# A change to a kernel

A Trainium2 kernel in raw Bass. Each change is traced through the code before it is run; then its result is given, and at the end why.

## The inputs

The reference program's inputs, by name, type and shape:

~~~text
L0_attn_x: float32 [8, 1024, 128]
L0_attn_A_log: float32 [128, 16]
L0_attn_D_param: float32 [128]
L0_attn_Wd: float32 [128, 128]
L0_attn_bd: float32 [128]
L0_attn_WB: float32 [128, 16]
L0_attn_bB: float32 [16]
L0_attn_WC: float32 [128, 16]
L0_attn_bC: float32 [16]
L0_attn_Wr: float32 [128, 4]
L0_attn_br: float32 [4]
L0_attn_up_w: float32 [4, 128, 512]
L0_attn_up_b: float32 [4, 512]
L0_attn_down_w: float32 [4, 512, 128]
L0_attn_down_b: float32 [4, 128]
L0_attn_ln_w: float32 [128]
L0_attn_ln_b: float32 [128]
L0_ffn_w_gate: int32 [384, 128]
L0_ffn_w_up: int32 [384, 128]
L0_ffn_w_down: int32 [128, 384]
~~~

## The kernel

This version passes the check below. Parts that the changes do not touch are left out, as marked.

~~~python
from contextlib import ExitStack
import numpy as np
import concourse.bass as bass
from concourse import mybir
F32 = mybir.dt.float32
F32R = mybir.dt.float32r
BF16 = mybir.dt.bfloat16
I32 = mybir.dt.int32
U32 = mybir.dt.uint32
ALU = mybir.AluOpType
ACT = mybir.ActivationFunctionType
X = mybir.AxisListType.X
NB, L, D = 8, 1024, 128
S = 16
E, F = 4, 512
NF = F // 128
H = 384
NH = H // 128
HALF = 512
NJ = HALF // 128
EPS = 1e-5
INV127 = 1.0 / 127.0
CLIP_B, CLIP_H = 2.0, 100.0
SAFE_B, SAFE_H = 1.98, 90.0
NDECAY, NSTATE, NPROD, NC, NW = 6, 3, 3, 3, 3
ROWS = 128
MAX_BLOCKS = L // ROWS + E - 1
W_DOWN, W_UPB = F, 2 * F
W_COLS = 2 * F + NF
WARM = 26
EXP_LN = "natural_log_exp_and_others"
FIRST, LATE = 8, 9
SETUP = 21
class Chunk:
    def __init__(self, n, b, t0, w, before):
        self.n, self.b, self.t0, self.w = n, b, t0, w
        self.follows = t0 > 0
        self.tiles = w // ROWS
        self.halves = max(1, w // HALF)
        self.hw = min(w, HALF)
        self.hj = self.hw // ROWS
        self.blocks = self.tiles + E - 1
        self.groups = [(k, min(k + 4, self.blocks)) for k in range(0, self.blocks, 4)]
        p = before
        self.tiles0 = p.tiles0 + p.tiles if p else 0
        self.halves0 = p.halves0 + p.halves if p else 0
        self.twos0 = p.twos0 + S * (p.halves == 2) if p else 0
        self.blocks0 = p.blocks0 + p.blocks if p else 0
        self.groups0 = p.groups0 + len(p.groups) if p else 0
        self.with_half = [(p.with_half[c] + (p.halves > c)) if p else 0 for c in range(2)]
        self.with_group = [(p.with_group[g] + (len(p.groups) > g)) if p else 0 for g in range(3)]
CHUNKS = []
for _b in range(NB):
    for _t, _w in [(0, L)]:
        CHUNKS.append(Chunk(len(CHUNKS), _b, _t, _w, CHUNKS[-1] if CHUNKS else None))
NCH = len(CHUNKS)
PE_ORDER = [
# ... lines 58 to 69 left out
    (-2, "x_turn", 1), (-1, "up", 6), (-1, "down", 5), (-2, "x_rest", 1), (0, "add", 11), (-2, "ff_up", 1, 0),
    (-2, "ff_up", 1, 1), (-1, "down", 6), (-1, "up", 7), (-2, "ff_up", 1, 2), (0, "spread", 14, 0),
    (1, "b_spread", 1), (-2, "ff_up", 1, 3), (-2, "ff_up", 1, 4), (0, "spread", 14, 1), (-1, "down", 7),
    (-2, "ff_up", 1, 5), (-1, "up", 8), (-2, "ff_down", 1), (-2, "ff_part", 1, 0), (-2, "ff_part", 1, 1),
    (0, "spread", 15, 0), (-2, "ff_part", 1, 2), (-1, "down", 8), (0, "spread", 15, 1), (-1, "up", 9), (-1, "up", 10),
    (-1, "down", 9), (0, "add", 12), (1, "spread", 0, 0), (1, "spread", 0, 1), (-1, "down", 10), (0, "add", 13),
    (0, "add", 14), (0, "add", 15), (1, "spread", 1, 0), (1, "spread", 1, 1), (2, "z"),
]
ACT_ORDER = [
    (-2, "silu", 7), (-3, "gate", 1, 2), (-2, "result", 7), (-2, "silu", 8), (-2, "result", 8), (-2, "silu", 9),
    (-2, "silu", 10), (-2, "result", 9), (0, "decay", 0), (-2, "result", 10), (-3, "norm", 1, 2), (0, "decay", 1),
    (-1, "y_copy"), (0, "decay", 2), (-1, "yT_copy"), (0, "decay", 3), (0, "decay", 4), (1, "z_copy"), (1, "bc_copy"),
    (0, "decay", 5), (1, "softplus"), (0, "decay", 6), (0, "decay", 7), (-2, "norm", 0, 1), (-2, "x_high", 0),
    (0, "decay", 8), (-2, "x_low", 0), (0, "decay", 9), (-2, "gate", 0, 0), (-2, "gate", 0, 1), (-2, "gate", 0, 2),
    (-1, "router_exp"), (0, "decay", 10), (0, "decay", 11), (-1, "sort_copy", 0), (0, "decay", 12), (-1, "silu", 0),
    (1, "bc_mid"), (-1, "silu", 1), (-1, "result", 0), (-1, "silu", 2), (-1, "sort_copy", 1), (-1, "result", 1),
    (-1, "sort_copy", 2), (1, "widen"), (1, "x_scaled"), (-1, "silu", 3), (-1, "result", 2), (0, "decay", 13),
    (0, "decay", 14), (-2, "norm", 1, 1), (0, "decay", 15), (-1, "result", 3), (-1, "silu", 4), (-2, "norm", 0, 2),
    (-1, "silu", 5), (-1, "result", 4), (-2, "x_high", 1), (-1, "silu", 6), (-2, "x_low", 1), (-1, "result", 5),
    (-2, "gate", 1, 0), (-2, "gate", 1, 1), (-1, "result", 6),
]
DVE_ORDER = [
    (0, "scan", 8), (0, "scan_rest", 8), (-2, "ff_mul", 0, 0), (-2, "ff_mul", 0, 1), (1, "b_max"), (0, "scan", 9), (0, "scan_rest", 9), (-2, "ff_mul", 0, 2),
    (0, "scan", 10), (0, "scan_rest", 10), (-2, "affine", 1), (-2, "stats", 1, 1), (-2, "aggr", 1, 1), (0, "scan", 11), (0, "scan_rest", 11), (1, "bound", 0),
    (-2, "stats", 0, 2), (-2, "aggr", 0, 2), (0, "scan", 12), (0, "scan_rest", 12), (0, "scan", 13), (0, "scan_rest", 13), (1, "dx"), (1, "bound", 1), (1, "over"),
    (-2, "ff_mul", 1, 0), (-2, "ff_mul", 1, 1), (-1, "router_pick"), (-2, "ff_mul", 1, 2), (0, "scan", 14), (0, "scan_rest", 14),
    (1, "flag"), (-2, "stats", 1, 2), (-2, "aggr", 1, 2), (0, "scan", 15), (0, "scan_rest", 15), (1, "scan", 0), (1, "scan_rest", 0), (1, "scan", 1), (1, "scan_rest", 1), (1, "scan", 2), (1, "scan_rest", 2),
    (0, "router_shift"), (1, "scan", 3), (1, "scan_rest", 3), (0, "slots"), (-1, "combine", 0), (1, "scan", 4), (1, "scan_rest", 4), (-1, "stats", 0, 0), (-1, "aggr", 0, 0),
    (1, "scan", 5), (1, "scan_rest", 5), (-1, "centre", 0), (1, "scan", 6), (1, "scan_rest", 6), (-1, "affine", 0), (-1, "stats", 0, 1), (-1, "aggr", 0, 1), (1, "scan", 7), (1, "scan_rest", 7),
    (-1, "combine", 1), (-1, "stats", 1, 0), (-1, "aggr", 1, 0), (-1, "centre", 1), (2, "delta"),
]
POOL_ORDER = [
    (-1, "prod", 12), (-1, "prod", 13), (-1, "prod", 14), (-3, "rstd", 1, 2), (-1, "prod", 15), (0, "prod", 0),
    (-2, "gather", 0), (-2, "gather", 1), (-2, "gather", 2), (0, "prod", 1), (-2, "gather", 3), (-2, "gather", 4),
    (0, "prod", 2), (-1, "scatter", 0), (0, "prod", 3), (-1, "scatter", 1), (0, "prod", 4), (-2, "x_shift", 1),
    (-2, "gather", 5), (-2, "gather", 6), (-2, "rstd", 0, 0), (-1, "scatter", 2), (-2, "gather", 7),
    (-1, "scatter", 3), (-2, "rstd", 0, 1), (-1, "scatter", 4), (0, "prod", 5), (-1, "scatter", 5),
    (-1, "scatter", 6), (-1, "scatter", 7), (-2, "rstd", 1, 0), (0, "prod", 6), (0, "prod", 7), (1, "bc_rest"),
    (0, "prod", 8), (0, "prod", 9), (1, "bound_input"), (-2, "rstd", 1, 1), (0, "prod", 10), (-1, "x_shift", 0),
    (-2, "rstd", 0, 2), (0, "prod", 11),
]
SP_ORDER = [
    (-2, "c", 4), (-3, "weights", 0), (-3, "weights", 1), (-3, "weights", 2), (-2, "c", 5), (-2, "c", 6),
    (-2, "c", 7), (-3, "rows"), (-2, "c", 8), (-2, "c", 9), (-2, "c", 10), (-3, "weights", 3), (-3, "x"),
    (-3, "weights", 4), (-3, "weights", 5), (-2, "c", 11), (-2, "c", 12), (-3, "weights", 6), (-2, "c", 13),
    (-3, "weights", 7), (-3, "weights", 8), (-2, "c", 14), (-3, "weights", 9), (-1, "over"), (-3, "store", 0),
    (-3, "weights", 10), (-2, "c", 15), (-1, "c", 0), (-1, "c", 1), (0, "xT"), (-3, "store", 1), (-3, "store", 2),
    (-1, "c", 2), (-1, "c", 3),
]
PE_FIRST = [
]
ACT_FIRST = [
]
DVE_FIRST = [
]
POOL_FIRST = [
]
SP_FIRST = [
]
PE_LAST = [
    (-1, "warm"), (-1, "x_turn", 0), (-1, "x_rest", 0), (-1, "ff_up", 0, 0), (-1, "ff_up", 0, 1), (-1, "ff_up", 0, 2),
    (-1, "ff_up", 0, 3), (-1, "ff_up", 0, 4), (-1, "ff_down", 0), (-1, "ff_up", 0, 5), (-1, "ff_part", 0, 0),
    (-1, "ff_part", 0, 1), (-1, "ff_part", 0, 2), (-1, "x_turn", 1), (-1, "x_rest", 1), (-1, "ff_up", 1, 0),
    (-1, "ff_up", 1, 1), (-1, "ff_up", 1, 2), (-1, "ff_up", 1, 3), (-1, "ff_down", 1), (-1, "ff_up", 1, 4),
    (-1, "ff_up", 1, 5), (-1, "ff_part", 1, 0), (-1, "ff_part", 1, 1), (-1, "ff_part", 1, 2),
]
ACT_LAST = [
# ... lines 137 to 142 left out
DVE_LAST = [
    (-1, "affine", 1), (-1, "stats", 1, 1), (-1, "aggr", 1, 1), (-1, "ff_mul", 0, 0), (-1, "ff_mul", 0, 1), (-1, "ff_mul", 0, 2),
    (-1, "ff_mul", 1, 0), (-1, "ff_mul", 1, 1), (-1, "ff_mul", 1, 2), (-1, "stats", 0, 2), (-1, "aggr", 0, 2), (-1, "stats", 1, 2), (-1, "aggr", 1, 2),
]
POOL_LAST = [
    (-1, "x_shift", 1), (-2, "rstd", 1, 2), (-1, "gather", 0), (-1, "gather", 1), (-1, "gather", 2),
    (-1, "gather", 3), (-1, "gather", 4), (-1, "gather", 5), (-1, "rstd", 0, 0), (-1, "gather", 6), (-1, "gather", 7),
    (-1, "rstd", 0, 1), (-1, "rstd", 1, 0), (-1, "rstd", 1, 1), (-1, "rstd", 0, 2), (-1, "rstd", 1, 2),
]
SP_LAST = [
# ... lines 153 to 161 left out
def ff_bank(c, h):
    return "T" if c.n == NCH - 1 and h == 1 else "D"
def banks_of(c, task):
    name = task[0]
# ... lines 166 to 196 left out
def iterations():
    ahead = [t[0] for order in (PE_ORDER, ACT_ORDER, DVE_ORDER, POOL_ORDER, SP_ORDER) for t in order]
    return range(-max(ahead), NCH - min(ahead))
def tasks(first, order, last):
    own = {tuple(t) for t in first} | {(NCH + k, *task) for k, *task in last}
    for n, *task in first:
        yield (CHUNKS[n], *task)
    for i in iterations():
        for ahead, *task in order:
            if 0 <= i + ahead < NCH and exists(CHUNKS[i + ahead], task) and (i + ahead, *task) not in own:
                yield (CHUNKS[i + ahead], *task)
    for k, *task in last:
        yield (CHUNKS[NCH + k], *task)
def count_fills():
    number, so_far = {}, {}
    for c, *task in tasks(PE_FIRST, PE_ORDER, PE_LAST):
        if task[0] not in ("spread", "skip", "add", "ff_part", "warm"):
            for b in banks_of(c, task):
                so_far[b] = so_far.get(b, 0) + 1
                number[b, c.n, tuple(task)] = so_far[b]
    return number
FILLS = count_fills()
def fills(bank, c, task):
    return FILLS[bank, c.n, tuple(task)]
def ssm_moe_ffn_kernel(nc, xT, x, a_log, d_param, wd, bd, wbc, bbc, wr, br, w_pack, biases, aux,
                       ln_w, ln_b, wg, wu, wdn, ident_c, sel_c, rev_c, out):
    ctx = ExitStack()
    with ctx:
        def sb(name, shape, dt=F32):
            return ctx.enter_context(nc.sbuf_tensor(name, shape, dt))
        def pb(name, shape, dt=F32):
            return ctx.enter_context(nc.psum_tensor(name, shape, dt))
        def sem(name):
            return ctx.enter_context(nc.semaphore(name))
# ... lines 231 to 239 left out
        bd_sb = sb("bd_sb", [D, 1])
# ... lines 241 to 261 left out
        xT_sb = sb("xT_sb", [D, 2, L])
        zb = sb("zb", [D, L])
        sp = sb("sp", [D, L])
# ... lines 265 to 267 left out
        delta = sb("delta", [D, 2, L])
        dx = sb("dx", [D, 2, L])
# ... lines 270 to 275 left out
        over = sb("over", [D, 4])
# ... lines 277 to 283 left out
        prod = sb("prod", [D, NPROD, L])
# ... lines 285 to 314 left out
        rstd = sb("rstd", [128, 2, NJ])
        minus_mean = sb("minus_mean", [128, 2, NJ])
        shift = sb("shift", [128, 2, NJ])
        c_rows = nc.dram_tensor("c_rows", (2, S, L), F32, kind="Internal").ap()
        rows_in = nc.dram_tensor("rows_in", (MAX_BLOCKS * ROWS, D), F32, kind="Internal").ap()
        rows_out = nc.dram_tensor("rows_out", (MAX_BLOCKS * ROWS, D), F32, kind="Internal").ap()
        psB = pb("psB", [D, L])
        psY = pb("psY", [128, 2 * NJ, D])
        bank = {n: pb("ps" + n, [128, HALF]) for n in ("U0", "U1", "D", "T")}
# ... lines 324 to 333 left out
        xT_in = [sem(f"xT_in{k}") for k in range(2)]
# ... lines 335 to 340 left out
        softplus_steps = sem("softplus_steps")
        delta_ready = sem("delta_ready")
        dx_ready = sem("dx_ready")
# ... lines 344 to 350 left out
        decay_ready = sem("decay_ready")
        inp_ready = sem("inp_ready")
# ... lines 353 to 387 left out
        def wait(eng, s, value):
            if value > 0:
                eng.wait_ge(s, value)
        def tokens(t, c, h):
            return t[:, h * HALF:h * HALF + c.hw]
        block = ctx.enter_context(nc.Block())
        @block.sync
        def _(sp_):
            def load_c(c, s):
                g = S * c.n + s
                if s == 0:
                    sp_.wait_ge(c_stored, 16 * (c.n + 1))
                wait(sp_, prod_ready, g - NC + 1)
                sp_.dma_start(c_wide[:, g % NC, 0:c.w], c_rows[c.n % 2, s:s + 1, 0:c.w].to_broadcast([D, c.w])
                              ).then_inc(c_in[g % NC], 16)
            def run(c, name, *args):
# ... lines 404 to 411 left out
                if name == "xT" and n > 0:
                    wait(sp_, state_ready, S * (c.n - 1))
                    wait(sp_, x_abs_ready, c.n - 1)
                    wait(sp_, skip_summed, c.n - 1)
                    wait(sp_, dx_ready, c.n - 1)
                    sp_.dma_start(xT_sb[:, c.n % 2, 0:c.w], xT[c.b][:, c.t0:c.t0 + c.w]).then_inc(xT_in[c.n % 2], 16)
                if name == "over":
                    sp_.wait_ge(flag_steps, 2 * n + 1)
                    sp_.dma_start(over_row[:, :], over[:, :]).then_inc(over_in, 16)
                if name == "weights":
                    (k,) = args
# ... lines 423 to 445 left out
            first = CHUNKS[0]
            sp_.dma_start(xT_sb[:, 0, 0:first.w], xT[0][:, 0:first.w]).then_inc(xT_in[0], 16)
            for dst, src in (
                (wd_sb[:, :], wd), (wbc_sb[:, :], wbc), (ident[:, :], ident_c), (bd_sb[:, :], bd), (bbc_sb[:, :], bbc),
# ... lines 450 to 473 left out
            sp_.wait_ge(c_stored, 16 * NCH)
            sp_.wait_ge(stored, 16 * (CHUNKS[-1].groups0 + len(CHUNKS[-1].groups)))
            for h in range(2):
                sp_.wait_ge(out_done[h], 16 * (CHUNKS[-1].with_half[h] + (CHUNKS[-1].halves > h)))
        @block.tensor
        def _(pe):
            def spread_b(c, s, h):
                g = S * c.n + s
                p = c if s > 0 else CHUNKS[c.n - 1]
                if h == 0 and g > 0 and p.halves == 2:
                    pe.wait_ge(first_scanned, c.twos0 + s if s > 0 else p.twos0 + S)
                else:
                    wait(pe, state_ready, g)
# ... lines 487 to 492 left out
            def add_turned(c, term, src, first, last, done):
                for j in range(c.tiles):
                    mm = pe.matmul(psY[:, j, :], src[:, j * ROWS:(j + 1) * ROWS], ident[:, :], is_transpose=True,
                                   start=(first and j % NJ == 0), stop=last, skip_group_check=True)
                mm.then_inc(done, 1)
            def add_skip(c):
                wait(pe, y_copied, c.n)
                pe.wait_ge(xT_in[c.n % 2], 16 * (c.n // 2 + 1))
                for j in range(c.tiles):
                    mm = pe.matmul(psY[:, j, :], xT_sb[:, c.n % 2, j * ROWS:(j + 1) * ROWS], diag[:, :],
                                   start=(j % NJ == 0), stop=False, skip_group_check=True)
                mm.then_inc(skip_summed, 1)
            def add_state(c, s):
                g = S * c.n + s
                pe.wait_ge(prod_ready, g + 1)
                add_turned(c, s, prod[:, g % NPROD, :], False, s == S - 1, summed)
            def add_ff(c, h, m):
                u, d = f"U{(m + NH) % 2}", ff_bank(c, h)
                pe.wait_ge(drained[u], fills(u, c, ("ff_up", h, m + NH)))
                for j in range(c.hj):
                    cols = slice(j * 128, (j + 1) * 128)
                    mm = pe.matmul(bank[d][:, cols], hh[:, m, cols], wdn_sb[:, m, :], start=False,
                                   stop=(m == NH - 1), skip_group_check=True)
                if m == NH - 1:
                    mm.then_inc(filled[d], 1)
            def keep_clock(c):
                pe.wait_ge(state_ready, S * (c.n + 1))
                pe.wait_ge(gathered[0], 16 * NJ * (c.with_half[0] + 1))
                for k in range(WARM):
                    pe.matmul(psB[:, 0:HALF], sel[:, 0:1].to_broadcast([128, 128]), parts[:, c.n % 2, 0:HALF], start=True, stop=True)
            def fill(b, c, task):
                wait(pe, drained[b], fills(b, c, task) - 1)
            def run(c, name, *args):
# ... lines 526 to 538 left out
                if name in ("z", "bc"):
                    pe.wait_ge(xT_in[n % 2], 16 * (n // 2 + 1))
                    for h in range(c.halves):
                        fill(banks[h], c, task)
# ... lines 543 to 570 left out
                if name == "logits":
                    pe.wait_ge(yT_copied, c.halves0 + c.halves)
                    if n == 0:
                        pe.wait_ge(consts_in, 16 * LATE)
# ... lines 575 to 638 left out
                if name == "x_rest":
# ... lines 640 to 642 left out
                    fill(d, c, task)
                    pe.matmul(bank[d][:, 0:c.hw], minus_ident[:, :], x1h[:, 0:c.hw], start=False, stop=True,
                              skip_group_check=True).then_inc(filled[d], 1)
                if name == "ff_up":
# ... lines 647 to 650 left out
                    fill(u, c, task)
                    pe.matmul(bank[u][:, 0:c.hw], w[:, m * 128:(m + 1) * 128], x1h[:, 0:c.hw], start=True, stop=False)
                    pe.wait_ge(x_low_ready[h], c.with_half[h] + 1)
                    pe.matmul(bank[u][:, 0:c.hw], w[:, m * 128:(m + 1) * 128], x1l[:, 0:c.hw], start=False, stop=True
                              ).then_inc(filled[u], 1)
                if name == "ff_down":
# ... lines 657 to 662 left out
            pe.wait_ge(first_in, 16 * FIRST)
            pe.wait_ge(consts_ready, 2)
            for t in tasks(PE_FIRST, PE_ORDER, PE_LAST):
                run(*t)
        @block.scalar
        def _(act):
            table = ["exp"]
            nc.scalar.preload_act_table_set(EXP_LN)
            def exp_table():
                if table[0] != "exp":
                    nc.scalar.preload_act_table_set(EXP_LN)
                    table[0] = "exp"
            act.wait_ge(first_in, 16 * FIRST)
            nc.scalar.activation(a_sb[:, :], a_sb[:, :], ACT.Exp).then_inc(setup_act, 1)
            act.wait_ge(setup_act, 1)
            nc.scalar.activation(a_sb[:, :], a_sb[:, :], ACT.Copy, scale=-1.0).then_inc(consts_ready, 1)
            act.wait_ge(consts_ready, 1)
            def run(c, name, *args):
                n = c.n
                w = slice(0, c.w)
                if name == "z_copy":
                    wait(act, flag_steps, 2 * n - 1)
                    for h, u in enumerate(("U0", "U1")[:c.halves]):
                        act.wait_ge(filled[u], fills(u, c, ("z",)))
                        nc.scalar.activation(tokens(zb, c, h), bank[u][:, 0:c.hw], ACT.Identity, bias=bd_sb[:, 0:1]
                                             ).then_inc(drained[u], 1)
                if name == "bc_copy":
                    wait(act, parts_ready, n)
                    wait(act, c_stored, 16 * n)
                    if n > 0:
                        act.wait_ge(drained["T"], fills("T", CHUNKS[n - 1], ("b_turn",)))
                    for h, u in enumerate(("U0", "U1")[:c.halves]):
                        act.wait_ge(filled[u], fills(u, c, ("bc",)))
                        nc.scalar.activation(tokens(bcf, c, h), bank[u][:, 0:c.hw], ACT.Identity, bias=bbc_sb[:, 0:1]
                                             ).then_inc(drained[u], 1)
                    wait(act, b_ready, S * CHUNKS[n - 1].halves0 if n > 0 else 0)
                    wait(act, prod_ready, S * (n - 1))
                    for u in ("U0", "U1")[:c.halves]:
                        act.wait_ge(drained[u], fills(u, c, ("bc",)))
                    nc.scalar.activation(parts[:, n % 2, w], bcf[:, w], ACT.Copy).then_inc(parts_high, 1)
                    act.dma_start(c_rows[n % 2, :, w], bcf[S:2 * S, w]).then_inc(c_stored, 16)
                if name == "bc_mid":
                    act.wait_ge(rest_ready, n + 1)
                    nc.scalar.activation(parts[64:96, n % 2, w], rest[64:96, w], ACT.Copy).then_inc(parts_ready, 1)
                if name == "softplus":
                    exp_table()
                    wait(act, flag_steps, 2 * n - 1)
                    for u in ("U0", "U1")[:c.halves]:
                        act.wait_ge(drained[u], fills(u, c, ("z",)))
                    nc.scalar.activation(sp[:, w], zb[:, w], ACT.Abs).then_inc(softplus_steps, 1)
                    act.wait_ge(softplus_steps, 3 * n + 1)
                    nc.scalar.activation(sp[:, w], sp[:, w], ACT.Exp, scale=-1.0).then_inc(softplus_steps, 1)
                    act.wait_ge(softplus_steps, 3 * n + 2)
                    nc.scalar.activation(sp[:, w], sp[:, w], ACT.Ln, bias=1.0).then_inc(softplus_steps, 1)
                if name == "x_scaled":
                    act.wait_ge(xT_in[n % 2], 16 * (n // 2 + 1))
                    act.wait_ge(delta_ready, n + 1)
                    nc.scalar.activation(x_abs[:, w], xT_sb[:, n % 2, w], ACT.Abs).then_inc(x_abs_ready, 1)
                if name == "widen":
                    act.wait_ge(delta_ready, n + 1)
                    nc.scalar.activation(dinv[:, w], delta[:, n % 2, w], ACT.Identity, bias=inv_alpha[:, 0:1]
                                         ).then_inc(dinv_ready, 1)
                if name == "decay":
                    (s,) = args
                    exp_table()
                    g = S * n + s
                    act.wait_ge(delta_ready, n + 1)
                    wait(act, state_ready, g - NDECAY + 1)
                    nc.scalar.activation(decay[:, g % NDECAY, w], delta[:, n % 2, w], ACT.Exp, scale=a_sb[:, s:s + 1]
                                         ).then_inc(decay_ready, 1)
                if name == "y_copy":
                    act.wait_ge(summed, S * (n + 1))
                    for h in range(2):
                        if n > 1:
                            p = CHUNKS[n - 2]
                            wait(act, mixed[h], p.with_half[h] + (p.halves > h))
                    for h in range(c.halves):
# ... lines 740 to 742 left out
                if name == "yT_copy":
                    if n > 0:
                        act.wait_ge(filled["T"], fills("T", CHUNKS[n - 1], ("logits",)))
                    for h, t in enumerate(banks_of(c, ("yT_turn",))):
                        act.wait_ge(filled[t], fills(t, c, ("yT_turn",)))
                        nc.scalar.activation(tokens(yT, c, h), bank[t][:, 0:c.hw], ACT.Copy).then_inc(drained[t], 1)
                        act.wait_ge(drained[t], fills(t, c, ("yT_turn",)))
                        act.sem_inc(yT_copied, 1)
# ... lines 751 to 764 left out
                if name == "silu":
# ... lines 766 to 770 left out
                    for f in range(NF):
                        ins = nc.scalar.activation(hid[:, k % 2, f, :], bank[u][:, f * ROWS:(f + 1) * ROWS], ACT.Silu,
                                                   bias=weights[:, q % NW, W_UPB + f:W_UPB + f + 1])
                    ins.then_inc(drained[u], 1)
                if name == "result":
# ... lines 776 to 803 left out
                if name == "x_high":
# ... lines 805 to 807 left out
                    if h > 0 or n > 0:
                        p = (c, h - 1) if h > 0 else (CHUNKS[n - 1], CHUNKS[n - 1].halves - 1)
                        u = f"U{(2 * NH - 1) % 2}"
                        act.wait_ge(filled[u], fills(u, p[0], ("ff_up", p[1], 2 * NH - 1)))
                    nc.scalar.activation(x1h[:, 0:c.hw], bank[d][:, 0:c.hw], ACT.Copy).then_inc(drained[d], 1)
                    act.wait_ge(drained[d], fills(d, c, ("x_turn", h)))
                    act.sem_inc(x_high_ready[h], 1)
                if name == "x_low":
                    (h,) = args
                    d = ff_bank(c, h)
                    act.wait_ge(filled[d], fills(d, c, ("x_rest", h)))
                    nc.scalar.activation(x1l[:, 0:c.hw], bank[d][:, 0:c.hw], ACT.Copy).then_inc(drained[d], 1)
                    act.wait_ge(drained[d], fills(d, c, ("x_rest", h)))
                    act.sem_inc(x_low_ready[h], 1)
# ... lines 822 to 836 left out
        def _(dve):
            v = nc.vector
            steps = [0]
            def setup(ins):
                steps[0] += 1
                ins.then_inc(setup_dve, 1)
                dve.wait_ge(setup_dve, steps[0])
# ... lines 844 to 863 left out
            setup(v.tensor_copy(sel[:, :], selcol[:, :]))
            setup(v.tensor_scalar(minus_ident[:, :], ident[:, :], -1.0, None, ALU.mult))
            setup(v.tensor_scalar(ident127[:, :], ident[:, :], 127.0, None, ALU.mult))
            dve.wait_ge(ff_in, 48)
            stage = prod[:, 0:2, :].rearrange("p n t -> p (n t)").bitcast(I32)
            setup(v.tensor_copy(wg_sb[:, :], stage[:, 0:H]))
            setup(v.tensor_copy(wu_sb[:, :], stage[:, H:2 * H]))
            setup(v.tensor_copy(wdn_sb[:, :, :].rearrange("p m d -> p (m d)"), stage[:, 2 * H:3 * H]))
            assert steps[0] == SETUP
            def wide(t, n, d, partitions=128):
                return t.rearrange("p (n o) -> p n o", o=1).to_broadcast([partitions, n, d])
            def again(t, n, d, partitions=128):
                return t.rearrange("p (o e) -> p o e", o=1).to_broadcast([partitions, n, d])
# ... lines 877 to 894 left out
            def slow_input(c):
                p = psB[:, 0:c.w]
                v.tensor_tensor(p, delta[:, c.n % 2, 0:c.w], p, ALU.mult).then_inc(slow_steps, 1)
                dve.wait_ge(slow_steps, 1)
                v.tensor_scalar(p, p, CLIP_B, -CLIP_B, ALU.min, ALU.max).then_inc(slow_steps, 1)
                dve.wait_ge(slow_steps, 2)
                dve.sem_clear(slow_steps)
                v.tensor_tensor(p, p, xT_sb[:, c.n % 2, 0:c.w], ALU.mult).then_inc(inp_ready, c.halves)
            def slow_scan(c, s):
                g = S * c.n + s
                a = decay[:, g % NDECAY, :]
                st = state[:, g % NSTATE, :]
                def step(now, before):
                    if before is None:
                        v.tensor_copy(st[:, now], psB[:, now]).then_inc(slow_steps, 1)
                    else:
                        v.scalar_tensor_tensor(out=st[:, now], in0=a[:, now], scalar=before,
                                               in1=psB[:, now], op0=ALU.mult, op1=ALU.add).then_inc(slow_steps, 1)
                    dve.wait_ge(slow_steps, 1)
                    v.tensor_scalar(st[:, now], st[:, now], CLIP_H, -CLIP_H, ALU.min, ALU.max
                                    ).then_inc(slow_steps, 1)
                    dve.wait_ge(slow_steps, 2)
                    dve.sem_clear(slow_steps)
                step(slice(0, 1), carry[:, s:s + 1] if c.follows else None)
                with dve.Fori(1, c.w) as t:
                    step(bass.ds(t, 1), st[:, bass.ds(t - 1, 1)])
                if c.halves == 2:
                    v.tensor_copy(st[:, 0:1], st[:, 0:1]).then_inc(first_scanned, 1)
                v.tensor_copy(st[:, c.w - 1:c.w], st[:, c.w - 1:c.w]).then_inc(state_ready, 1)
            def run(c, name, *args):
                n = c.n
                w = slice(0, c.w)
                if name == "b_max":
                    dve.wait_ge(filled["T"], fills("T", c, ("b_turn",)))
                    v.tensor_reduce(bmax[:, 0:c.tiles],
                                    bank["T"][:, 0:32 * c.tiles].rearrange("p (j s) -> p j s", s=32)[:, :, 0:S],
                                    X, ALU.max, apply_absolute_value=True).then_inc(drained["T"], 1)
                if name == "delta":
                    dve.wait_ge(softplus_steps, 3 * (n + 1))
                    wait(dve, decay_ready, S * (n - 1))
                    v.scalar_tensor_tensor(out=delta[:, n % 2, w], in0=zb[:, w], scalar=0.0, in1=sp[:, w],
                                           op0=ALU.max, op1=ALU.add).then_inc(delta_ready, 1)
                if name == "dx":
                    dve.wait_ge(xT_in[n % 2], 16 * (n // 2 + 1))
                    dve.wait_ge(delta_ready, n + 1)
                    v.tensor_tensor(dx[:, n % 2, w], delta[:, n % 2, w], xT_sb[:, n % 2, w], ALU.mult
                                    ).then_inc(dx_ready, 1)
                if name == "bound":
                    (h,) = args
                    dve.wait_ge(delta_ready, n + 1)
                    dve.wait_ge(parts_ready, n + 1)
                    dve.wait_ge(filled["T"], fills("T", c, ("b_spread", h)))
                    dve.wait_ge(bnd_ready, n + 1)
                    cols = bank["T"][:, 0:c.hw]
                    v.memset(holder[:, :], 0.0)
                    v.tensor_tensor_reduce(tokens(x_abs, c, h), delta[:, n % 2, h * HALF:h * HALF + c.hw], cols, 1.0, 0.0,
                                           ALU.mult, ALU.max, peak[:, h:h + 1])
                    v.tensor_tensor_reduce(tokens(bnd, c, h), tokens(bnd, c, h), cols, 1.0, 0.0,
                                           ALU.mult, ALU.max, peak[:, 2 + h:3 + h]).then_inc(drained["T"], 1)
                if name == "over":
                    dve.wait_ge(drained["T"], fills("T", c, ("b_spread", c.halves - 1)))
                    v.tensor_tensor(over[:, :], peak[:, :], limits[:, :], ALU.is_gt).then_inc(flag_steps, 1)
                if name == "flag":
                    dve.wait_ge(over_in, 16 * (n + 1))
                    v.tensor_reduce(clip_flag[:, :], over_row[:, :], X, ALU.max).then_inc(flag_steps, 1)
                    dve.wait_ge(flag_steps, 2 * n + 2)
                if name == "router_shift":
                    if n == 0:
                        dve.wait_ge(consts_in, 16 * LATE)
                        v.memset(onesb[:, :], 1.0)
                        v.tensor_copy(lower[:, :], aux_sb[:, 0:128])
# ... lines 966 to 970 left out
                    dve.wait_ge(drained["T"], fills("T", c, ("logits",)))
                    v.tensor_reduce(rsmall[:, 0, j], rs[:, j, :], X, ALU.max).then_inc(router_steps, 1)
                    dve.wait_ge(router_steps, 7 * n + 1)
                    v.tensor_tensor(rs[:, j, :], rs[:, j, :], wide(rsmall[:, 0, j], c.tiles, E), ALU.subtract
                                    ).then_inc(router_steps, 2)
                    dve.wait_ge(router_steps, 7 * n + 3)
                    v.scalar_tensor_tensor(out=rcode[:, j, :], in0=rs[:, j, :], scalar=0.0,
                                           in1=again(rev_sb[:, :], c.tiles, E),
                                           op0=ALU.is_equal, op1=ALU.mult).then_inc(router_steps, 1)
                    dve.wait_ge(router_steps, 7 * n + 4)
                    v.tensor_reduce(rsmall[:, 1, j], rcode[:, j, :], X, ALU.max).then_inc(router_steps, 1)
                    dve.wait_ge(router_steps, 7 * n + 5)
                    v.tensor_tensor(chosen[:, j, :], rcode[:, j, :], wide(rsmall[:, 1, j], c.tiles, E), ALU.is_equal
# ... lines 984 to 990 left out
                if name == "slots":
# ... lines 992 to 1004 left out
                    dve.wait_ge(slot_steps, 7 * n + 2)
                    v.tensor_tensor_scan(bounds, ones_e[:, :], n_blocks, 0.0, ALU.mult, ALU.add).then_inc(slot_steps, 1)
                    v.tensor_tensor_scan(first_block[:, 1:1 + E], ones_e[:, :], n_blocks, 0.0, ALU.mult, ALU.add
                                         ).then_inc(slot_steps, 1)
                    dve.wait_ge(slot_steps, 7 * n + 3)
# ... lines 1010 to 1012 left out
                    v.scalar_tensor_tensor(out=place, in0=again(first_block[:, 0:E], c.tiles, E),
                                           scalar=float(ROWS), in1=t[:, 0:m].rearrange("p (j e) -> p j e", e=E),
                                           op0=ALU.mult, op1=ALU.add).then_inc(slot_steps, 1)
                    dve.wait_ge(slot_steps, 7 * n + 5)
                    v.tensor_reduce(expert_f, passed[:, 0:c.blocks, :], X, ALU.add).then_inc(expert_ready, 1)
# ... lines 1018 to 1020 left out
                    dve.wait_ge(slot_steps, 7 * n + 6)
                    v.tensor_tensor(place, place, chosen[:, 0:c.tiles, :], ALU.mult).then_inc(slot_steps, 1)
                    dve.wait_ge(expert_ready, n + 1)
                    v.tensor_tensor(of_block[:, n % 2, 0:c.blocks], expert_f[0:96, :],
# ... lines 1025 to 1089 left out
                if name == "ff_mul":
# ... lines 1091 to 1093 left out
                    dve.wait_ge(filled[up], fills(up, c, ("ff_up", h, m + NH)))
                    v.scalar_tensor_tensor(out=hh[:, m, 0:c.hw], in0=bank[up][:, 0:c.hw], scalar=INV127,
                                           in1=hh[:, m, 0:c.hw], op0=ALU.mult, op1=ALU.mult
                                           ).then_inc(drained[up], 1)
                if name == "scan":
                    (s,) = args
                    g = S * n + s
                    if s == 0:
                        clips[0] = dve.value_load(clip_flag[0:1, 0:1], min_val=0, max_val=128)
                        dve.wait_ge(dx_ready, n + 1)
                    wait(dve, prod_ready, g - NSTATE + 1)
                    spreads = S * c.halves0 + s * c.halves
                    with dve.If(clips[0] > 0):
                        dve.wait_ge(b_ready, spreads + c.halves)
                        slow_input(c)
                        dve.wait_ge(decay_ready, g + 1)
                        dve.wait_ge(inp_ready, spreads + c.halves)
                        slow_scan(c, s)
                    with dve.Else():
                        for h in range(c.halves):
                            dve.wait_ge(b_ready, spreads + h + 1)
                            v.tensor_tensor(tokens(psB, c, h), dx[:, n % 2, h * HALF:h * HALF + c.hw], tokens(psB, c, h),
                                            ALU.mult).then_inc(inp_ready, 1)
                        dve.wait_ge(decay_ready, g + 1)
                        dve.wait_ge(inp_ready, spreads + 1)
                        before = carry[:, s:s + 1] if c.follows else 0.0
                        v.tensor_tensor_scan(state[:, g % NSTATE, 0:c.hw], decay[:, g % NDECAY, 0:c.hw],
                                             tokens(psB, c, 0), before, ALU.mult, ALU.add
                                             ).then_inc(first_scanned if c.halves == 2 else state_ready, 1)
                    dve.nop()
                    if c.halves == 1:
                        keep_state(c, s)
                if name == "scan_rest":
                    (s,) = args
                    g = S * n + s
                    with dve.If(clips[0] > 0):
                        dve.nop()
                    with dve.Else():
                        dve.wait_ge(inp_ready, S * c.halves0 + s * c.halves + 2)
                        dve.wait_ge(first_scanned, c.twos0 + s + 1)
                        v.tensor_tensor_scan(state[:, g % NSTATE, HALF:c.w], decay[:, g % NDECAY, HALF:c.w],
                                             tokens(psB, c, 1), state[:, g % NSTATE, HALF - 1:HALF], ALU.mult, ALU.add
                                             ).then_inc(state_ready, 1)
                    dve.nop()
                    keep_state(c, s)
            def keep_state(c, s):
                g = S * c.n + s
                if c.n + 1 < NCH and CHUNKS[c.n + 1].follows:
                    dve.wait_ge(state_ready, g + 1)
                    v.tensor_copy(carry[:, s:s + 1], state[:, g % NSTATE, c.w - 1:c.w])
            clips = [None]
            for t in tasks(DVE_FIRST, DVE_ORDER, DVE_LAST):
                run(*t)
        @block.gpsimd
        def _(pool):
            g_ = nc.gpsimd
            def run(c, name, *args):
                n = c.n
                w = slice(0, c.w)
                if name == "prod":
                    (s,) = args
                    g = S * n + s
                    if g == 0:
                        pool.wait_ge(setup_dve, SETUP)
                    pool.wait_ge(state_ready, g + 1)
                    pool.wait_ge(c_in[g % NC], 16 * (g // NC + 1))
                    wait(pool, summed, g - NPROD + 1)
                    g_.tensor_tensor(prod[:, g % NPROD, w], state[:, g % NSTATE, w], c_wide[:, g % NC, w], ALU.mult
                                     ).then_inc(prod_ready, 1)
                if name == "bc_rest":
                    pool.wait_ge(parts_high, n + 1)
                    wait(pool, flag_steps, 2 * n - 1)
                    g_.tensor_tensor(rest[:, w], bcf[:, w], parts[:, n % 2, w].bitcast(F32), ALU.subtract).then_inc(rest_ready, 1)
                if name == "bound_input":
                    pool.wait_ge(x_abs_ready, n + 1)
                    pool.wait_ge(dinv_ready, n + 1)
                    pool.wait_ge(parts_ready, n + 1)
                    g_.tensor_tensor(bnd[:, w], dinv[:, w], x_abs[:, w], ALU.mult).then_inc(bnd_ready, 1)
                if name == "scatter":
                    (j,) = args
                    if j == 0:
                        pool.wait_ge(zeroed, 32)
                        pool.wait_ge(slots_ready, n + 1)
                        pool.wait_ge(y_copied, n + 1)
                        for m in range(3):
                            wait(pool, sorted_in[m], 16 * c.with_group[m])
                        wait(pool, scattered, 16 * c.tiles0)
                    g_.indirect_dma_start(rows_in, bass.IndirectOffsetOnAxis(slot[:, n % 2, j:j + 1].bitcast(U32), 0),
                                          ytok[:, n % 2, j, :], None).then_inc(scattered, 16)
                if name == "gather":
                    (j,) = args
                    if j == 0:
                        pool.wait_ge(stored, 16 * (c.groups0 + len(c.groups)))
                    if j % NJ == 0:
                        wait(pool, mixed[j // NJ], c.with_half[j // NJ])
                    g_.indirect_dma_start(chosen_out[:, j, :], None, rows_out,
                                          bass.IndirectOffsetOnAxis(slot[:, n % 2, j:j + 1].bitcast(U32), 0)
                                          ).then_inc(gathered[j // NJ], 16)
                if name == "rstd":
                    h, k = args
                    turn = c.with_half[h]
                    hj = slice(0, c.hj)
                    pool.wait_ge(stats_steps[h], 3 * turn + k + 1)
                    wait(pool, normed[h], 2 * turn + max(k - 1, 0))
                    g_.tensor_tensor(ve[:, h, hj], mv[:, h, hj, 1], eps[:, int(k == 2), hj], ALU.add
                                     ).then_inc(rstd_steps, 1)
                    if k == 0:
                        pool.wait_ge(rstd_steps, 1)
                        pool.sem_clear(rstd_steps)
                        g_.tensor_tensor(rstd[:, h, hj], ve[:, h, hj], minus_half[:, hj], ALU.pow
                                         ).then_inc(rstd_ready[h], 1)
                        return
                    g_.tensor_tensor(minus_mean[:, h, hj], mv[:, h, hj, 0], minus_one[:, hj], ALU.mult
                                     ).then_inc(rstd_steps, 1)
                    pool.wait_ge(rstd_steps, 2)
                    g_.tensor_tensor(rstd[:, h, hj], ve[:, h, hj], minus_half[:, hj], ALU.pow).then_inc(rstd_steps, 1)
                    pool.wait_ge(rstd_steps, 3)
                    pool.sem_clear(rstd_steps)
                    g_.tensor_tensor(shift[:, h, hj], minus_mean[:, h, hj], rstd[:, h, hj], ALU.mult
                                     ).then_inc(rstd_ready[h], 1)
                if name == "x_shift":
                    (h,) = args
                    jj = slice(h * NJ, h * NJ + c.hj)
                    if n == 0 and h == 0:
                        pool.wait_ge(consts_in, 16 * LATE)
                    pool.wait_ge(xt_in, 16 * (n + 1))
                    lb = lnb_sb[:, :].rearrange("p (o d) -> p o d", o=1).to_broadcast([128, c.hj, D])
                    g_.tensor_tensor(xt[:, jj, :], xt[:, jj, :], lb, ALU.add).then_inc(shifted[h], 1)
            for t in tasks(POOL_FIRST, POOL_ORDER, POOL_LAST):
                run(*t)
def kernel(**inputs):
# ... lines 1225 to 1260 left out
    for name, v in arrays.items():
        v = np.ascontiguousarray(v)
        feed[f"in_{name}"] = v
        args.append(nc.dram_tensor(f"in_{name}", v.shape, mybir.dt.from_np(v.dtype), kind="ExternalInput").ap())
    out = nc.dram_tensor("out", (NB, L, D), F32, kind="ExternalOutput").ap()
# ... lines 1266 to 1269 left out
~~~

## The check

Each version is built for the chip and then run in the instruction-level simulator with its race detector on. The run must end, and the outputs must be finite and agree with the reference within bounds. A version can fail by a data race, a semaphore race, a deadlock, NaN or inf, wrong values, a read of memory that it has not written, or a refusal by the build. The simulator fills memory that was never written with NaN and refuses most reads of bytes that still belong to an earlier tile.

## Change 1, to the kernel above

~~~diff
--- before.py
+++ after.py
@@ -91,12 +91,12 @@
 DVE_ORDER = [
     (0, "scan", 8), (0, "scan_rest", 8), (-2, "ff_mul", 0, 0), (-2, "ff_mul", 0, 1), (1, "b_max"), (0, "scan", 9), (0, "scan_rest", 9), (-2, "ff_mul", 0, 2),
     (0, "scan", 10), (0, "scan_rest", 10), (-2, "affine", 1), (-2, "stats", 1, 1), (-2, "aggr", 1, 1), (0, "scan", 11), (0, "scan_rest", 11), (1, "bound", 0),
-    (-2, "stats", 0, 2), (-2, "aggr", 0, 2), (0, "scan", 12), (0, "scan_rest", 12), (0, "scan", 13), (0, "scan_rest", 13), (1, "dx"), (1, "bound", 1), (1, "over"),
+    (-2, "stats", 0, 2), (-2, "aggr", 0, 2), (0, "scan", 12), (0, "scan_rest", 12), (0, "scan", 13), (0, "scan_rest", 13), (1, "bound", 1), (1, "over"),
     (-2, "ff_mul", 1, 0), (-2, "ff_mul", 1, 1), (-1, "router_pick"), (-2, "ff_mul", 1, 2), (0, "scan", 14), (0, "scan_rest", 14),
     (1, "flag"), (-2, "stats", 1, 2), (-2, "aggr", 1, 2), (0, "scan", 15), (0, "scan_rest", 15), (1, "scan", 0), (1, "scan_rest", 0), (1, "scan", 1), (1, "scan_rest", 1), (1, "scan", 2), (1, "scan_rest", 2),
     (0, "router_shift"), (1, "scan", 3), (1, "scan_rest", 3), (0, "slots"), (-1, "combine", 0), (1, "scan", 4), (1, "scan_rest", 4), (-1, "stats", 0, 0), (-1, "aggr", 0, 0),
     (1, "scan", 5), (1, "scan_rest", 5), (-1, "centre", 0), (1, "scan", 6), (1, "scan_rest", 6), (-1, "affine", 0), (-1, "stats", 0, 1), (-1, "aggr", 0, 1), (1, "scan", 7), (1, "scan_rest", 7),
-    (-1, "combine", 1), (-1, "stats", 1, 0), (-1, "aggr", 1, 0), (-1, "centre", 1), (2, "delta"),
+    (-1, "combine", 1), (-1, "stats", 1, 0), (-1, "aggr", 1, 0), (-1, "centre", 1),
 ]
 POOL_ORDER = [
     (-1, "prod", 12), (-1, "prod", 13), (-1, "prod", 14), (-3, "rstd", 1, 2), (-1, "prod", 15), (0, "prod", 0),
@@ -104,8 +104,8 @@
     (0, "prod", 2), (-1, "scatter", 0), (0, "prod", 3), (-1, "scatter", 1), (0, "prod", 4), (-2, "x_shift", 1),
     (-2, "gather", 5), (-2, "gather", 6), (-2, "rstd", 0, 0), (-1, "scatter", 2), (-2, "gather", 7),
     (-1, "scatter", 3), (-2, "rstd", 0, 1), (-1, "scatter", 4), (0, "prod", 5), (-1, "scatter", 5),
-    (-1, "scatter", 6), (-1, "scatter", 7), (-2, "rstd", 1, 0), (0, "prod", 6), (0, "prod", 7), (1, "bc_rest"),
-    (0, "prod", 8), (0, "prod", 9), (1, "bound_input"), (-2, "rstd", 1, 1), (0, "prod", 10), (-1, "x_shift", 0),
+    (-1, "scatter", 6), (-1, "scatter", 7), (-2, "rstd", 1, 0), (0, "prod", 6), (1, "delta"), (0, "prod", 7), (1, "bc_rest"),
+    (0, "prod", 8), (0, "prod", 9), (1, "dx"), (1, "bound_input"), (-2, "rstd", 1, 1), (0, "prod", 10), (-1, "x_shift", 0),
     (-2, "rstd", 0, 2), (0, "prod", 11),
 ]
 SP_ORDER = [
@@ -684,7 +684,8 @@
                     wait(act, flag_steps, 2 * n - 1)
                     for h, u in enumerate(("U0", "U1")[:c.halves]):
                         act.wait_ge(filled[u], fills(u, c, ("z",)))
-                        nc.scalar.activation(tokens(zb, c, h), bank[u][:, 0:c.hw], ACT.Identity, bias=bd_sb[:, 0:1]
+                        nc.scalar.activation(tokens(zb, c, h), bank[u][:, 0:c.hw], ACT.Relu, bias=bd_sb[:, 0:1])
+                        nc.scalar.activation(tokens(sp, c, h), bank[u][:, 0:c.hw], ACT.Abs, bias=bd_sb[:, 0:1]
                                              ).then_inc(drained[u], 1)
                 if name == "bc_copy":
                     wait(act, parts_ready, n)
@@ -709,10 +710,8 @@
                     wait(act, flag_steps, 2 * n - 1)
                     for u in ("U0", "U1")[:c.halves]:
                         act.wait_ge(drained[u], fills(u, c, ("z",)))
-                    nc.scalar.activation(sp[:, w], zb[:, w], ACT.Abs).then_inc(softplus_steps, 1)
-                    act.wait_ge(softplus_steps, 3 * n + 1)
                     nc.scalar.activation(sp[:, w], sp[:, w], ACT.Exp, scale=-1.0).then_inc(softplus_steps, 1)
-                    act.wait_ge(softplus_steps, 3 * n + 2)
+                    act.wait_ge(softplus_steps, 2 * n + 1)
                     nc.scalar.activation(sp[:, w], sp[:, w], ACT.Ln, bias=1.0).then_inc(softplus_steps, 1)
                 if name == "x_scaled":
                     act.wait_ge(xT_in[n % 2], 16 * (n // 2 + 1))
@@ -929,16 +928,6 @@
                     v.tensor_reduce(bmax[:, 0:c.tiles],
                                     bank["T"][:, 0:32 * c.tiles].rearrange("p (j s) -> p j s", s=32)[:, :, 0:S],
                                     X, ALU.max, apply_absolute_value=True).then_inc(drained["T"], 1)
-                if name == "delta":
-                    dve.wait_ge(softplus_steps, 3 * (n + 1))
-                    wait(dve, decay_ready, S * (n - 1))
-                    v.scalar_tensor_tensor(out=delta[:, n % 2, w], in0=zb[:, w], scalar=0.0, in1=sp[:, w],
-                                           op0=ALU.max, op1=ALU.add).then_inc(delta_ready, 1)
-                if name == "dx":
-                    dve.wait_ge(xT_in[n % 2], 16 * (n // 2 + 1))
-                    dve.wait_ge(delta_ready, n + 1)
-                    v.tensor_tensor(dx[:, n % 2, w], delta[:, n % 2, w], xT_sb[:, n % 2, w], ALU.mult
-                                    ).then_inc(dx_ready, 1)
                 if name == "bound":
                     (h,) = args
                     dve.wait_ge(delta_ready, n + 1)
@@ -1164,6 +1153,18 @@
                     pool.wait_ge(parts_high, n + 1)
                     wait(pool, flag_steps, 2 * n - 1)
                     g_.tensor_tensor(rest[:, w], bcf[:, w], parts[:, n % 2, w].bitcast(F32), ALU.subtract).then_inc(rest_ready, 1)
+                if name == "delta":
+                    pool.wait_ge(softplus_steps, 2 * (n + 1))
+                    wait(pool, decay_ready, S * (n - 1))
+                    wait(pool, dx_ready, n - 1)
+                    wait(pool, inp_ready, S * c.halves0 - S * CHUNKS[n - 1].halves if n > 1 else 0)
+                    g_.tensor_tensor(delta[:, n % 2, w], zb[:, w], sp[:, w], ALU.add).then_inc(delta_ready, 1)
+                if name == "dx":
+                    pool.wait_ge(xT_in[n % 2], 16 * (n // 2 + 1))
+                    pool.wait_ge(delta_ready, n + 1)
+                    wait(pool, inp_ready, S * CHUNKS[n - 1].halves0 if n > 0 else 0)
+                    g_.tensor_tensor(dx[:, n % 2, w], delta[:, n % 2, w], xT_sb[:, n % 2, w], ALU.mult
+                                     ).then_inc(dx_ready, 1)
                 if name == "bound_input":
                     pool.wait_ge(x_abs_ready, n + 1)
                     pool.wait_ge(dinv_ready, n + 1)
~~~

### Trace

1. Hunks in order. DVE_ORDER loses `(1, "dx")` and `(2, "delta")`. POOL_ORDER gains `(1, "delta")` between prod 6 and prod 7, and `(1, "dx")` between prod 9 and `bound_input`. `z_copy` now writes zb by Relu and sp by Abs, two reads of each U bank with one `drained[u]` increment. `softplus` loses its Abs, so softplus_steps goes from 3 to 2 per chunk. The DVE bodies of delta and dx are removed. Pool bodies are added, with waits on softplus_steps, decay_ready, dx_ready, inp_ready, xT_in and delta_ready.

2. Does the arithmetic hold? Previously delta = max(zb,0) + ln(1+exp(-|zb|)), with zb = in + bias. The Trainium skill's ScalarE page gives ACTIVATE as func(scale*in+bias), so zb = relu(in+bd) and sp = |in+bd|. Exp with scale -1, then Ln with bias 1.0, gives the same softplus, and Pool adds the two. Relu and Abs are filler functions of every table set on that page, so the missing `exp_table()` in `z_copy` costs nothing. Values agree.

3. softplus_steps counts. n=0: Exp brings 1, wait 1, Ln brings 2; delta waits 2. n=3: starts at 6, Exp 7, `2 * n + 1` = 7, Ln 8; delta waits 8. n=7: 15, then 16. No printed line still uses a factor of 3.

4. Does one increment cover both activations of a bank? Abs carries `drained[u]`; Relu is before it in ScalarE's strict FIFO. `silu` has the same shape: NF activations with the increment on the last. PE refills the bank only after Abs. zb reaches Pool by drained, then softplus's wait on drained, then Ln's softplus_steps. Softplus's in-place Exp on sp also waits for drained of both banks. Count per bank remains one per fill. Operands are fp32 PSUM reads and SBUF writes, legal for ScalarE.

5. Overwriting zb and sp at chunk n while Pool's delta(n-1) may still read them? `wait(act, flag_steps, 2 * n - 1)` needs over(n-1). On DVE, over(n-1) follows bound(n-1), which waited `delta_ready, n`, an increment attached to Pool's delta(n-1). For n=1: flag_steps 1 implies delta_ready 1. The new early write of sp sits behind this same wait. Were x_abs, dinv or bnd to share bytes with zb, sp or rest (their allocations are left out), their readers bound_input(n-1) and bound(n-1) also finish before over(n-1), through bnd_ready. So this write is ordered.

6. What did delta in the DVE stream order silently? `x_scaled` and `widen` wait `delta_ready, n + 1`, which used to imply that bound(n-1) had passed on DVE. Now delta(n) implies softplus(n), which waited for over(n-1); ACT itself has made that wait. So x_abs(n) follows bound(n-1)'s x_abs writes, dinv(n) follows bound_input(n-1), and bnd(n) follows bound(n-1) through x_abs_ready. The lost program order is replaced.

7. delta[n%2] against readers of chunk n-2. Decays: `decay_ready, S * (n - 1)`; n=2 waits 16, all of chunk 0. Widen(n-2) precedes those decays on ACT. dx(n-2): `dx_ready, n - 1`. bound and slow_input are on DVE: the inp_ready wait is 16*halves0(n) - 16*2; n=2 gives 64-32 = 32, all of chunk 0's scan inputs; n=7 gives 224-32 = 192, chunks 0 to 5. bound(n-2) precedes scan(n-2) in DVE order, and over(n-1) covers it as well. The slow path adds c.halves at its last input multiply, so the total agrees in either branch.

8. dx[n%2] against scans of n-2: `S * CHUNKS[n - 1].halves0` is 0 for n=1, 32 for n=2, 192 for n=7. The last dx reader of chunk n-2 is its final h=1 multiply, which makes exactly that count. inp_ready is only incremented by DVE in order and no printed line clears it.

9. First reads of dx: scan s=0 waits `dx_ready, n + 1`, now across engines. slow_input also reads xT_sb; Pool's dx waited xT_in, so dx_ready carries that. SP's xT load for n waits `dx_ready, n - 1`, which still means that dx(n-2) has finished reading, whichever engine ran it. Pool's dx reads delta written by Pool: the skill's GPSIMD page warns that successive Pool instructions are no barrier between cores, but `pool.wait_ge(delta_ready, n + 1)` stands between, and partitions match.

10. Can Pool hang at delta(c)? It sits after prod(c-1,6), which needs scan(c-1,6), which needs decay(c-1,6); ACT issues that decay after softplus(c). So softplus(c) is already issued, and it cannot depend on prod(c-1,7), since ACT reaches z_copy and bc_copy(c) before decay(c-1,5). The other delta waits concern chunk c-2 or earlier, whose multiplies precede scan(c-1,6) on DVE. Trip c=0: iteration -1, no prods before it; z(0) comes from PE iteration -2. Trip c=7: iteration 6, the same pattern.

11. Can Pool hang at dx(c), and what waits behind it? xT_in(c) already served PE's z(c). inp_ready needs chunk c-2 only. bound_input comes after, needing x_scaled(c), which waits delta, earlier on Pool; bc_mid needs bc_rest(c), which comes after delta and prod 7, both runnable. ACT's widen after decay(c-1,12) needs state up to scan 6 only. bound(c,0) stands before scan(c-1,12) and already needed bnd_ready. No cycle.

12. The first iterations and the guards. `exists` is left out, so whether it filters these names by engine cannot be checked; it receives the same chunk and task tuples. iterations() keeps its bound 2 through PE's `(2, "z")`. n=0 avoids CHUNKS[-1] through both conditionals. Left-out setup might use delta or dx as staging, formerly ordered by DVE program order; the printed staging uses prod, and prod 0 retains its `setup_dve` wait. Nothing printed puts staging in delta or dx.

13. Legality: both Pool instructions are fp32 tensor_tensor over SBUF only, [128,1024] operands, no PSUM. No buffers were added.

14. Weighing. The riskiest new access is Pool's write of delta[n%2] while DVE bound or slow_input of n-2 could still read it; the inp_ready wait of 32*(n-1) closes it. The next is the early write of sp, closed by flag_steps 2n-1. No fault was found on printed lines; the remaining doubt lies in left-out setup and aliases. The forecast is that this version passes.

Verdict before the run: it passes the check (chance of passing: 86 in 100).

### Result

The version passed the check.

## Why change 1 passed

A near version deadlocked:

~~~text
DeadlockException: Deadlock detected!
simulate(): machine quiescent with 26 timeline(s) still parked — deadlock:
  core 0 I-1909: parked on SemWait { wait: SyncWait { sync_type: semaphore, id: 141, ant_name: Some("prod_ready"), wait_mode: sem_ge_imm, wait_value: Some(1), wait_reg: None }, receive_overhead_ns: 29 }
  core 0 I-19271: parked on SemWait { wait: SyncWait { sync_type: semaphore, id: 125, ant_name: Some("softplus_steps"), wait_mode: sem_ge_imm, wait_value: Some(4), wait_reg: None }, receive_overhead_ns: 35 }
[cut]
~~~

From that version to this one:

~~~diff
--- before.py
+++ after.py
@@ -105,8 +105,7 @@
     (-2, "gather", 5), (-2, "gather", 6), (-2, "rstd", 0, 0), (-1, "scatter", 2), (-2, "gather", 7),
     (-1, "scatter", 3), (-2, "rstd", 0, 1), (-1, "scatter", 4), (0, "prod", 5), (-1, "scatter", 5),
-    (-1, "scatter", 6), (-1, "scatter", 7), (-2, "rstd", 1, 0), (0, "prod", 6), (0, "prod", 7), (1, "bc_rest"),
+    (-1, "scatter", 6), (-1, "scatter", 7), (-2, "rstd", 1, 0), (0, "prod", 6), (1, "delta"), (0, "prod", 7), (1, "bc_rest"),
     (0, "prod", 8), (0, "prod", 9), (1, "dx"), (1, "bound_input"), (-2, "rstd", 1, 1), (0, "prod", 10), (-1, "x_shift", 0),
     (-2, "rstd", 0, 2), (0, "prod", 11),
-    (2, "delta"),
 ]
 SP_ORDER = [
~~~

The easiest place to break is the position of `(1, "delta")` on Pool. Pool runs in order, so a waiting delta holds back every later prod.

In the near version `(2, "delta")` ended POOL_ORDER, so delta(1) was issued in iteration -1, before prod(0,0) of iteration 0. I-19271 waits for softplus_steps 4, which is delta(1)'s `2 * (n + 1)`. ACT issues softplus(1) only in iteration 0, behind `(1, "z_copy")` and `(1, "bc_copy")`. The second of these waits for PE's bc(1) fill.

I-1909 waits for prod_ready 1. It is likely PE's `add_state` for (0,0), or else SP's load of c 3 or DVE's scan(0,3), whose waits are also 1. If PE's add comes ahead of bc(1), the ring closes: Pool waits on ACT, ACT on PE, and PE on prod(0,0) behind delta(1). That part of PE_ORDER is not printed, and the message is cut.

The passing line `(0, "prod", 6), (1, "delta"), (0, "prod", 7)` issues prod(0,0) to prod(0,6) first. Prod(0,6) needs scan 6, hence decay(0,6), which ACT issues after softplus(1). The rule comes from the code: an in-order queue must not wait on work that needs its own later entries.

On a chip. No chip run of this version is shown, and a pass in the simulator leaves that open.

The trace in hindsight. The forecast was right. Step 10 decided it: delta(c) stands behind prod(c-1,6), whose decay(c-1,6) ACT issues only after softplus(c). That is the ordering the near version lacked.

Recounted: softplus_steps 7 then 8 at n=3; inp_ready waits 32 and 192 at n=2 and n=7 in both new bodies; decay 12 needs scans through 6.

Step 14 ranks the delta overwrite as the riskiest access, while the near run shows placement as the failure that occurred; step 10 had closed it. Step 12 left `exists` and the left-out setup open; the pass settles both for the simulator. The skill's wait between Pool instructions, cited in step 9, is present in the code.

To carry over. When work moves to another engine's in-order queue, check at its exact place that everything it waits for can finish without any later entry of that queue, following the other engines' orders through the first iterations.
